# Re-timing the closing residual and layer norm of the second layer against the layer that fills h1, in the batch loop and in the final drain

A Trainium2 kernel in Tile, reviewed for correctness before it was run.

## The reference

~~~python
import numpy as np
import jax
import jax.numpy as jnp
def _softmax(x, axis=-1):
    return jax.nn.softmax(x, axis=axis)
def _gelu(x):
    return jax.nn.gelu(x, approximate=True)
def _silu(x):
    return jax.nn.silu(x)
def _sigmoid(x):
    return jax.nn.sigmoid(x)
def _layernorm(x, axis=-1, eps=1e-5):
    m = jnp.mean(x, axis=axis, keepdims=True)
    v = jnp.var(x, axis=axis, keepdims=True)
    return (x - m) / jnp.sqrt(v + eps)
def _scatter_add(tgt, idx, src, axis=0):
    return tgt.at[idx].add(src)
def _segment_sum(src, seg, n):
    return jax.ops.segment_sum(src, seg, n)
kernel_name = 'mk_adj_resnorm_d2_adj_256_610800'
def setup_inputs(seed: int = 0):
    np.random.seed(seed)
    _w = jnp.asarray
    def _rec_inputs():
        import jax
        import jax.numpy as jnp
        _gk = jax.random.key(seed)
        x = -0.0005207 + 1.001 * jax.random.normal(jax.random.fold_in(_gk, 1), (8, 2048, 256), jnp.float32)
        _a = jax.random.bernoulli(jax.random.fold_in(_gk, 2), 0.0078125, (2048, 2048))
        _a = jnp.logical_or(_a, jnp.swapaxes(_a, -1, -2))
        _a = jnp.logical_or(_a, jnp.eye(2048, dtype=bool))
        adj = _a.astype(jnp.int32)
        return x, adj
    x, adj = _rec_inputs()
    def _L0_gnn_setup():
        import jax, jax.numpy as jnp
        import numpy as np
        import math
        CHUNK = 256
        NUM_HEADS = 4
        EPS = 1e-05
        key = jax.random.key(seed)
        ks = jax.random.split(key, 12)
        B, N, F = (4, 2048, 256)
        x = jax.random.normal(ks[0], (B, N, F), dtype=jnp.float32)
        adj_matrix = jax.random.randint(ks[1], (N, N), 0, 2, dtype=jnp.int32)
        s = 1.0 / math.sqrt(F)
        Wq = jax.random.normal(ks[2], (F, F), dtype=jnp.float32) * s
        bq = jnp.zeros((F,), dtype=jnp.float32)
        Wk = jax.random.normal(ks[3], (F, F), dtype=jnp.float32) * s
        bk = jnp.zeros((F,), dtype=jnp.float32)
        Wv = jax.random.normal(ks[4], (F, F), dtype=jnp.float32) * s
        bv = jnp.zeros((F,), dtype=jnp.float32)
        Wo = jax.random.normal(ks[5], (F, F), dtype=jnp.float32) * s
        bo = jnp.zeros((F,), dtype=jnp.float32)
        gamma = jnp.ones((F,), dtype=jnp.float32)
        beta = jnp.zeros((F,), dtype=jnp.float32)
        return {'x': x, 'adj_matrix': adj_matrix, 'Wq': Wq, 'bq': bq, 'Wk': Wk, 'bk': bk, 'Wv': Wv, 'bv': bv, 'Wo': Wo, 'bo': bo, 'gamma': gamma, 'beta': beta}
    _L0_gnn_all = _L0_gnn_setup()
    _L0_gnn_in = {k: v for k, v in _L0_gnn_all.items() if k in ('Wq', 'bq', 'Wk', 'bk', 'Wv', 'bv', 'Wo', 'bo', 'gamma', 'beta', )}
    del _L0_gnn_all
    def _L1_gnn_setup():
        import jax, jax.numpy as jnp
        import numpy as np
        B, N, IN_F = (8, 1024, 256)
        N_H, D_F = (4, 64)
        NEG_SLOPE = 0.2
        key = jax.random.key(seed)
        k1, k2, k3, k4 = jax.random.split(key, 4)
        h = jax.random.normal(k1, (B, N, IN_F), dtype=jnp.float32)
        adj = jax.random.randint(k2, (N, N), 0, 2, dtype=jnp.int32)
        W = jax.random.normal(k3, (IN_F, N_H * D_F), dtype=jnp.float32) * IN_F ** (-0.5)
        a = jax.random.normal(k4, (N_H, 2 * D_F), dtype=jnp.float32) * D_F ** (-0.5)
        return {'h': h, 'adj': adj, 'W': W, 'a': a}
    _L1_gnn_all = _L1_gnn_setup()
    _L1_gnn_in = {k: v for k, v in _L1_gnn_all.items() if k in ('W', 'a', )}
    del _L1_gnn_all
    return {
        "x": x,
        "adj": adj,
        "L0_gnn_Wq": _L0_gnn_in["Wq"],
        "L0_gnn_bq": _L0_gnn_in["bq"],
        "L0_gnn_Wk": _L0_gnn_in["Wk"],
        "L0_gnn_bk": _L0_gnn_in["bk"],
        "L0_gnn_Wv": _L0_gnn_in["Wv"],
        "L0_gnn_bv": _L0_gnn_in["bv"],
        "L0_gnn_Wo": _L0_gnn_in["Wo"],
        "L0_gnn_bo": _L0_gnn_in["bo"],
        "L0_gnn_gamma": _L0_gnn_in["gamma"],
        "L0_gnn_beta": _L0_gnn_in["beta"],
        "L1_gnn_W": _L1_gnn_in["W"],
        "L1_gnn_a": _L1_gnn_in["a"],
    }
def reference(x, adj, L0_gnn_Wq, L0_gnn_bq, L0_gnn_Wk, L0_gnn_bk, L0_gnn_Wv, L0_gnn_bv, L0_gnn_Wo, L0_gnn_bo, L0_gnn_gamma, L0_gnn_beta, L1_gnn_W, L1_gnn_a):
    import jax
    import jax.numpy as jnp
    def _L0_gnn_ref(x, adj_matrix, Wq, bq, Wk, bk, Wv, bv, Wo, bo, gamma, beta):
        import jax, jax.numpy as jnp
        import numpy as np
        import math
        CHUNK = 256
        NUM_HEADS = 4
        EPS = 1e-05
        B, N, Fin = x.shape
        H = NUM_HEADS
        Dout = Wq.shape[0]
        Dh = Dout // H
        Nc = N // CHUNK
        q = (x @ Wq.T + bq).reshape(B, N, H, Dh).transpose(0, 2, 1, 3)
        k = (x @ Wk.T + bk).reshape(B, N, H, Dh).transpose(0, 2, 1, 3)
        v = (x @ Wv.T + bv).reshape(B, N, H, Dh).transpose(0, 2, 1, 3)
        kc = k.reshape(B, H, Nc, CHUNK, Dh)
        vc = v.reshape(B, H, Nc, CHUNK, Dh)
        scores = jnp.einsum('bhnd,bhjcd->bhnjc', q, kc) / jnp.sqrt(jnp.asarray(Dh, dtype=q.dtype))
        scores = jnp.clip(scores, -10.0, 10.0)
        mask = adj_matrix.reshape(N, Nc, CHUNK)[None, None]
        scores = jnp.where(mask == 0, jnp.asarray(-10.0, scores.dtype), scores)
        attn = jax.nn.softmax(scores, axis=-1)
        ctx = jnp.einsum('bhnjc,bhjcd->bhnd', attn, vc)
        ctx = ctx.transpose(0, 2, 1, 3).reshape(B, N, Dout)
        out = ctx @ Wo.T + bo
        out = out + x
        mu = jnp.mean(out, axis=-1, keepdims=True)
        var = jnp.mean(jnp.square(out - mu), axis=-1, keepdims=True)
        out = (out - mu) * jax.lax.rsqrt(var + EPS) * gamma + beta
        return out
    def _L1_gnn_ref(h, adj, W, a):
        import jax, jax.numpy as jnp
        import numpy as np
        B, N, IN_F = (8, 1024, 256)
        N_H, D_F = (4, 64)
        NEG_SLOPE = 0.2
        Wh = (h @ W).reshape(h.shape[0], h.shape[1], N_H, D_F)
        a_src, a_dst = (a[:, :D_F], a[:, D_F:])
        s_src = jnp.einsum('bnhd,hd->bnh', Wh, a_src)
        s_dst = jnp.einsum('bnhd,hd->bnh', Wh, a_dst)
        e = s_src[:, :, None, :] + s_dst[:, None, :, :]
        e = jnp.where(e > 0, e, NEG_SLOPE * e)
        mask = (adj != 0)[None, :, :, None]
        e = jnp.where(mask, e, -jnp.inf)
        alpha = jax.nn.softmax(e, axis=2)
        alpha = jnp.nan_to_num(alpha, nan=0.0)
        h_out = jnp.einsum('bijh,bjhd->bihd', alpha, Wh)
        h_out = h_out.reshape(h.shape[0], h.shape[1], N_H * D_F)
        return jax.nn.elu(h_out)
    x = _layernorm(x + _L0_gnn_ref(x, adj, L0_gnn_Wq, L0_gnn_bq, L0_gnn_Wk, L0_gnn_bk, L0_gnn_Wv, L0_gnn_bv, L0_gnn_Wo, L0_gnn_bo, L0_gnn_gamma, L0_gnn_beta), axis=-1)
    x = _layernorm(x + _L1_gnn_ref(x, adj, L1_gnn_W, L1_gnn_a), axis=-1)
    return x
~~~

## The kernel before

This version read memory that it had not written, or went out of bounds:

~~~text
RuntimeError: Attempt to read data for sbuf tensor h1_95 (id: 8) accessed memory that's uninitialized
~~~

~~~python
from contextlib import ExitStack
import concourse.bass as bass
import concourse.tile as tile
from concourse import mybir
from concourse.masks import make_identity
from concourse._compat import with_exitstack
F32 = mybir.dt.float32
BF16 = mybir.dt.bfloat16
I32 = mybir.dt.int32
I8 = mybir.dt.int8
U8 = mybir.dt.uint8
AF = mybir.ActivationFunctionType
ALU = mybir.AluOpType
AX = mybir.AxisListType
P = 128
CH = 512
@with_exitstack
def adj_resnorm_kernel(
    ctx: ExitStack,
    tc: tile.TileContext,
    x: bass.AP,
    adj: bass.AP,
    wqT: bass.AP,
    bq: bass.AP,
    wkT: bass.AP,
    bk: bass.AP,
    wvT: bass.AP,
    bv: bass.AP,
    woT: bass.AP,
    bo: bass.AP,
    gamma: bass.AP,
    beta: bass.AP,
    w1: bass.AP,
    a_src: bass.AP,
    a_dst: bass.AP,
    out: bass.AP,
):
    nc = tc.nc
    B, N, F = x.shape
    H, D = a_src.shape
    NT = N // P
    NCH = N // CH
    KC = F // P
    HP = H // 2
    D1 = D + 1
    EPS = 1e-5
    SLOPE = 0.2
    CHUNK = 256
    NK = N // CHUNK
    KT = CHUNK // P
    QT = CH // P
    CLIP = 10.0 * 8.0
    FAR = 100.0
    BANKS = (6, 5, 5)
    assert D == 64 and KC == HP and 2 * D == P and sum(BANKS) == NT
    QS = HP * NK
    SLOTS = NCH * QS
    UNITS = [(m, h) for m in range(len(BANKS)) for h in range(H)]
    FIRST = [sum(BANKS[:m]) for m in range(len(BANKS))]
    TILES = len(UNITS) * NT
    STEP = TILES // SLOTS
    WIDE = max(BANKS)
    JG = 4
    assert TILES == STEP * SLOTS and NT % JG == 0
    consts = ctx.enter_context(tc.tile_pool(name="consts", bufs=1))
    big = ctx.enter_context(tc.tile_pool(name="big", bufs=1))
    prp = ctx.enter_context(tc.tile_pool(name="prp", bufs=4))
    ep = ctx.enter_context(tc.tile_pool(name="ep", bufs=4))
    slabs = ctx.enter_context(tc.tile_pool(name="slabs", bufs=4))
    edges = ctx.enter_context(tc.tile_pool(name="edges", bufs=3))
    blocks = ctx.enter_context(tc.tile_pool(name="blocks", bufs=2))
    small = ctx.enter_context(tc.tile_pool(name="small", bufs=2))
    psA = ctx.enter_context(tc.tile_pool(name="psA", bufs=2, space=bass.MemoryType.PSUM))
    psC = ctx.enter_context(tc.tile_pool(name="psC", bufs=1, space=bass.MemoryType.PSUM))
    psL = ctx.enter_context(tc.tile_pool(name="psL", bufs=2, space=bass.MemoryType.PSUM))
    psM = ctx.enter_context(tc.tile_pool(name="psM", bufs=1, space=bass.MemoryType.PSUM))
    ctx.enter_context(
        tc.manual_schedule(
            engines={
                mybir.EngineType.PE,
                mybir.EngineType.Activation,
                mybir.EngineType.DVE,
                mybir.EngineType.Pool,
                mybir.EngineType.SP,
            }
        )
    )
    qT = big.tile([P, KC, N], F32, tag="qT", name="qT")
    kT = big.tile([P, KC, N], F32, tag="kT", name="kT")
    h1 = big.tile([P, NT, F], F32, tag="h1", name="h1")
    vaug = big.tile([P, NT, H, D1], F32, tag="vaug", name="vaug")
    clipD = [tc.dram_tile([P, NT, CH], I8, name=f"clipD{q}") for q in range(NCH)]
    edgeD = [tc.dram_tile([P, NT, n * P], U8, name=f"edgeD{m}") for m, n in enumerate(BANKS)]
    rowD = tc.dram_tile([B, H, N], F32, name="rowD")
    x1D = tc.dram_tile([B, NCH, P, QT, F], F32, name="x1D")
    identb = consts.tile([P, P], BF16, tag="identb", name="identb")
    make_identity(nc, identb)
    identf = consts.tile([P, P], F32, tag="identf", name="identf")
    make_identity(nc, identf)
    def weights(ap, name):
        t = consts.tile([P, KC, F], F32, tag=name, name=name)
        nc.scalar.dma_start(out=t, in_=ap.rearrange("(c p) f -> p c f", p=P))
        return t
    def column(ap, name):
        t = consts.tile([P, KC], F32, tag=name, name=name)
        nc.scalar.dma_start(out=t, in_=ap.rearrange("(c p) -> p c", p=P))
        return t
    def row(ap, name):
        t = consts.tile([P, F], F32, tag=name, name=name)
        nc.scalar.dma_start(out=t, in_=ap.partition_broadcast(P))
        return t
    wk_sb = weights(wkT, "wk_sb")
    bk_sb = column(bk, "bk_sb")
    wv_sb = weights(wvT, "wv_sb")
    wq_sb = weights(wqT, "wq_sb")
    bq_sb = column(bq, "bq_sb")
    wo_sb = weights(woT, "wo_sb")
    bv_sb = column(bv, "bv_sb")
    bo_sb = row(bo, "bo_sb")
    gamma_sb = row(gamma, "gamma_sb")
    beta_sb = row(beta, "beta_sb")
    w1_sb = consts.tile([P, KC, F + 2 * H], F32, tag="w1_sb", name="w1_sb")
    nc.scalar.dma_start(out=w1_sb[:, :, :F], in_=w1.rearrange("(c p) f -> p c f", p=P))
    nhalf = consts.tile([P, QT], F32, tag="nhalf", name="nhalf")
    nc.gpsimd.memset(nhalf, -0.5)
    nc.gpsimd.memset(vaug[:, :, :, D:D1], 1.0)
    def finish_constants():
        for k, a in enumerate((a_src, a_dst)):
            a_sb = small.tile([P, F], F32, tag="hh", name="a_sb")
            nc.scalar.dma_start(out=a_sb, in_=a.rearrange("h d -> (h d)").partition_broadcast(P))
            for c in range(KC):
                wa = small.tile([P, F], F32, tag="ee", name="wa")
                nc.vector.tensor_mul(wa, w1_sb[:, c, :F], a_sb)
                nc.vector.tensor_reduce(
                    w1_sb[:, c, F + k * H : F + (k + 1) * H],
                    wa.rearrange("p (h d) -> p h d", h=H),
                    AX.X,
                    ALU.add,
                )
        pb0 = psM.tile([P, CH], F32, tag="psM", name="pb0")
        for c in range(KC):
            nc.tensor.matmul(
                pb0[:, :F],
                lhsT=bv_sb[:, c : c + 1].to_broadcast([P, P]),
                rhs=wo_sb[:, c, :],
                start=(c == 0),
                stop=(c == KC - 1),
            )
        nc.vector.scalar_tensor_tensor(
            bo_sb, pb0[:, :F], float(NK), bo_sb, op0=ALU.mult, op1=ALU.add
        )
        nc.vector.tensor_sub(beta_sb, beta_sb, bo_sb)
    outgoing = []
    def send():
        while outgoing:
            outgoing.pop(0)()
    def mask_piece(t, m):
        n, j0 = BANKS[m], FIRST[m]
        send()
        araw = ep.tile([P, WIDE * P], I32, tag="e", name="araw")
        nc.sync.dma_start(
            out=araw[:, : n * P], in_=adj[t * P : (t + 1) * P, j0 * P : (j0 + n) * P]
        )
        ab = small.tile([P, WIDE * P], BF16, tag="hh", name="ab")
        nc.vector.tensor_scalar(ab[:, : n * P], araw[:, : n * P], 0, None, ALU.not_equal)
        pm = psL.tile([P, WIDE, P], BF16, tag="psL", name="pm")
        for k in range(n):
            nc.tensor.transpose(pm[:, k, :], ab[:, k * P : (k + 1) * P], identb)
        clip = small.tile([P, WIDE, P], I8, tag="ee", name="clip")
        nc.vector.tensor_scalar(clip[:, :n], pm[:, :n], 2 * CLIP, -CLIP, ALU.mult, ALU.add)
        edge = small.tile([P, WIDE, P], U8, tag="hp", name="edge")
        nc.scalar.copy(edge[:, :n], pm[:, :n])
        q, u = t // QT, t % QT
        mi = max(k for k in range(len(BANKS)) if FIRST[k] <= t)
        at = (t - FIRST[mi]) * P
        def stores():
            nc.sync.dma_start(
                out=clipD[q][:, j0 : j0 + n, u * P : (u + 1) * P], in_=clip[:, :n]
            )
            nc.sync.dma_start(out=edgeD[mi][:, j0 : j0 + n, at : at + P], in_=edge[:, :n])
        outgoing.append(stores)
    def load_x(b, g, name):
        t = blocks.tile([P, QT, F], F32, tag="xb", name=name)
        nc.sync.dma_start(
            out=t, in_=x[b, g * CH : (g + 1) * CH, :].rearrange("(t p) f -> p t f", p=P)
        )
        return t
    def transposed(src, name):
        dst = blocks.tile([P, KC, CH], F32, tag="xT", name=name)
        pt = psA.tile([P, KC, CH], F32, tag="psA", name="pt")
        for c in range(KC):
            for k in range(QT):
                nc.tensor.transpose(
                    pt[:, c, k * P : (k + 1) * P], src[:, k, c * P : (c + 1) * P], identf
                )
        nc.scalar.copy(dst, pt)
        return dst
    def project(b, g):
        cols = slice(g * CH, (g + 1) * CH)
        st = {}
        def load():
            st["x"] = load_x(b, g, "xp")
        def turn():
            st["xT"] = transposed(st["x"], "xT")
        def linear(dst, w, bias):
            pp = psA.tile([P, KC, CH], F32, tag="psA", name="pp")
            for c in range(KC):
                for kc in range(KC):
                    nc.tensor.matmul(
                        pp[:, c, :],
                        lhsT=w[:, kc, c * P : (c + 1) * P],
                        rhs=st["xT"][:, kc, :],
                        start=(kc == 0),
                        stop=(kc == KC - 1),
                    )
            for c in range(KC):
                nc.scalar.activation(
                    dst[:, c, cols], pp[:, c, :], AF.Identity, bias=bias[:, c : c + 1]
                )
        def values():
            pv = psA.tile([P, QT, F], F32, tag="psA", name="pv")
            for u in range(QT):
                for kc in range(KC):
                    nc.tensor.matmul(
                        pv[:, u, :],
                        lhsT=st["xT"][:, kc, u * P : (u + 1) * P],
                        rhs=wv_sb[:, kc, :],
                        start=(kc == 0),
                        stop=(kc == KC - 1),
                    )
            nc.scalar.copy(
                vaug[:, QT * g : QT * (g + 1), :, :D],
                pv.rearrange("p t (h d) -> p t h d", h=H),
            )
        return [
            load,
            turn,
            lambda: linear(kT, wk_sb, bk_sb),
            values,
            lambda: linear(qT, wq_sb, bq_sb),
        ]
    where = [(s // QS, s % QS // NK, s % NK) for s in range(SLOTS)]
    slab_of, probs, raws, accs = {}, {}, {}, {}
    def load_slab(s):
        q, hp, c = where[s]
        slab = slabs.tile([P, KT, CH], I8, tag="slab", name="slab")
        nc.sync.dma_start(out=slab, in_=clipD[q][:, KT * c : KT * (c + 1), :])
        slab_of[s] = slab
    def scores(s):
        q, hp, c = where[s]
        slab = slab_of.pop(s)
        cols = slice(q * CH, (q + 1) * CH)
        pss = []
        for u in range(KT):
            t = KT * c + u
            ps = psA.tile([P, 2, CH], F32, tag="psA", name="ps")
            for k in range(2):
                rows = slice(k * D, (k + 1) * D)
                nc.tensor.matmul(
                    ps[:, k, :],
                    lhsT=kT[rows, hp, t * P : (t + 1) * P],
                    rhs=qT[rows, hp, cols],
                    start=True,
                    stop=True,
                )
            pss.append(ps)
        probs[s] = []
        for u in range(KT):
            pr = prp.tile([P, 2, CH], F32, tag="pr", name="pr")
            nc.vector.scalar_tensor_tensor(
                pr,
                pss[u],
                -CLIP,
                slab[:, u, :].unsqueeze(1).to_broadcast([P, 2, CH]),
                op0=ALU.max,
                op1=ALU.min,
            )
            probs[s].append(pr)
    def exps(s, u):
        pr = probs[s][u]
        nc.scalar.activation(pr, pr, AF.Exp, scale=0.125)
    def product(s, k):
        q, hp, c = where[s]
        if k == 0:
            raws[s] = small.tile([P, 2, QT, D1], F32, tag="raw", name="raw")
        pc = psC.tile([P, QT, D1], F32, tag="psC", name="pc")
        for i in range(QT):
            for u in range(KT):
                for z in range(2):
                    nc.tensor.matmul(
                        pc[z * D : (z + 1) * D, i, :],
                        lhsT=probs[s][u][:, k, i * P + z * D : i * P + (z + 1) * D],
                        rhs=vaug[:, KT * c + u, 2 * hp + k, :],
                        start=(u == 0),
                        stop=(u == KT - 1),
                    )
        nc.scalar.copy(raws[s][:, k], pc)
    def normalize(s):
        q, hp, c = where[s]
        raw = raws.pop(s)
        del probs[s]
        rd = small.tile([P, 2, QT, 1], F32, tag="rd", name="rd")
        nc.vector.reciprocal(rd, raw[:, :, :, D:D1])
        if c == 0:
            accs[q, hp] = small.tile([P, QT, 2, D], F32, tag="acc", name="acc")
        accv = accs[q, hp].rearrange("p t k d -> p k t d")
        part = accv
        if c:
            part = small.tile([P, 2, QT, D], F32, tag="part", name="part", bufs=1)
        nc.gpsimd.tensor_mul(part, raw[:, :, :, :D], rd.to_broadcast([P, 2, QT, D]))
        if c:
            nc.gpsimd.tensor_add(accv, accv, part)
    def context(q, hp):
        acc = accs.pop((q, hp))
        pt = psM.tile([P, CH], F32, tag="psM", name="pt")
        for i in range(QT):
            nc.tensor.transpose(
                pt[:, i * P : (i + 1) * P], acc[:, i].rearrange("p k d -> p (k d)"), identf
            )
        nc.scalar.copy(qT[:, hp, q * CH : (q + 1) * CH], pt)
    def rstd_of(src, name):
        mv = small.tile([P, QT, 2], F32, tag="mv", name="mv_" + name)
        for k in range(QT):
            st = small.tile([P, 6], F32, tag="st", name="st_" + name)
            nc.vector.bn_stats(st, src[:, k, :])
            nc.vector.bn_aggr(mv[:, k, :], st)
        rs = small.tile([P, QT], F32, tag="rs", name="rs_" + name)
        nc.vector.tensor_scalar(rs, mv[:, :, 1], EPS, None, ALU.add)
        nc.gpsimd.tensor_tensor(rs, rs, nhalf, ALU.pow)
        return mv, rs
    def scaled(dst, src, mv, rs):
        for k in range(QT):
            nc.vector.tensor_scalar(
                dst[:, k, :],
                src[:, k, :],
                mv[:, k, 0:1],
                rs[:, k : k + 1],
                ALU.subtract,
                ALU.mult,
            )
    def between(b, g, sd, waug, wide):
        st = {}
        def load():
            st["r"] = load_x(b, g, "xg")
        def bias():
            r = st["r"]
            nc.gpsimd.tensor_add(r, r, bo_sb.unsqueeze(1).to_broadcast([P, QT, F]))
            st["y"] = blocks.tile([P, QT, F], F32, tag="y", name="y")
        def output(us):
            n = len(us)
            if n == QT:
                po = psA.tile([P, QT, F], F32, tag="psA", name="po")
            else:
                po = psM.tile([P, 2, F], F32, tag="psM", name="po")
            for k, u in enumerate(us):
                t = QT * g + u
                for c in range(KC):
                    nc.tensor.matmul(
                        po[:, k, :],
                        lhsT=qT[:, c, t * P : (t + 1) * P],
                        rhs=wo_sb[:, c, :],
                        start=(c == 0),
                        stop=(c == KC - 1),
                    )
            here = slice(us[0], us[0] + n)
            nc.vector.tensor_add(st["y"][:, here, :], po, st["r"][:, here, :])
        def norm_a():
            nc.gpsimd.tensor_add(
                st["r"], st["r"], beta_sb.unsqueeze(1).to_broadcast([P, QT, F])
            )
            st["a"] = rstd_of(st["y"], "a")
        def affine(us):
            y, r = st["y"], st["r"]
            mv, rs = st["a"]
            for k in us:
                nc.vector.scalar_tensor_tensor(
                    y[:, k, :], y[:, k, :], mv[:, k, 0:1], gamma_sb, op0=ALU.subtract, op1=ALU.mult
                )
                nc.vector.scalar_tensor_tensor(
                    y[:, k, :], y[:, k, :], rs[:, k : k + 1], r[:, k, :], op0=ALU.mult, op1=ALU.add
                )
        def norm_b():
            st["b"] = rstd_of(st["y"], "b")
        def finish():
            scaled(st["y"], st["y"], *st["b"])
            y = st["y"]
            outgoing.append(lambda: nc.sync.dma_start(out=x1D[b, g], in_=y))
        def turn(c):
            if c == 0:
                st["x1T"] = blocks.tile([P, KC, CH], F32, tag="xT", name="x1T")
            pt = psM.tile([P, CH], F32, tag="psM", name="pt")
            for k in range(QT):
                nc.tensor.transpose(
                    pt[:, k * P : (k + 1) * P], st["y"][:, k, c * P : (c + 1) * P], identf
                )
            nc.scalar.copy(st["x1T"][:, c, :], pt)
        def turn_all():
            st["x1T"] = transposed(st["y"], "x1T")
        def values(us):
            n, t = len(us), QT * g + us[0]
            if n == 1:
                pw = psM.tile([P, 1, CH], F32, tag="psM", name="pw")
            else:
                pw = psA.tile([P, 2, CH], F32, tag="psA", name="pw")
            for k, u in enumerate(us):
                for c in range(KC):
                    nc.tensor.matmul(
                        pw[:, k, : F + 2 * H],
                        lhsT=st["x1T"][:, c, u * P : (u + 1) * P],
                        rhs=w1_sb[:, c, :],
                        start=(c == 0),
                        stop=(c == KC - 1),
                    )
            nc.scalar.copy(
                waug[:, t : t + n, :, :D], pw[:, :, :F].rearrange("p k (h d) -> p k h d", h=H)
            )
            nc.scalar.copy(
                sd[:, :, t : t + n], pw[:, :, F : F + 2 * H].rearrange("p k x -> p x k")
            )
        if wide:
            return [
                load,
                bias,
                lambda: output((0, 1, 2, 3)),
                norm_a,
                lambda: affine((0, 1, 2, 3)),
                norm_b,
                finish,
                turn_all,
                lambda: values((0, 1)),
                lambda: values((2, 3)),
            ]
        return [
            load,
            bias,
            lambda: output((0, 1)),
            lambda: output((2, 3)),
            norm_a,
            lambda: affine((0, 1)),
            lambda: affine((2, 3)),
            norm_b,
            finish,
            lambda: turn(0),
            lambda: turn(1),
            lambda: values((0,)),
            lambda: values((1,)),
            lambda: values((2,)),
            lambda: values((3,)),
        ]
    def factors(b, sd, waug):
        s, d = sd[:, :H, :], sd[:, H:, :]
        top = small.tile([P, H], F32, tag="top", name="top")
        topb = top.unsqueeze(2).to_broadcast([P, H, NT])
        ed = small.tile([P, H, NT], F32, tag="ed", name="ed", bufs=1)
        gd = small.tile([P, H, NT], F32, tag="gd", name="gd")
        st = {}
        def most():
            nc.vector.tensor_reduce(top, d, AX.X, ALU.max)
            pt = psM.tile([P, CH], F32, tag="psM", name="pt")
            nc.tensor.transpose(pt[:H, :P], top, identf)
            st["most"] = small.tile([H, 1], F32, tag="most", name="most")
            nc.vector.tensor_reduce(st["most"], pt[:H, :P], AX.X, ALU.max)
        def spread():
            pb = psM.tile([P, CH], F32, tag="psM", name="pb")
            nc.tensor.matmul(
                pb[:, :H],
                lhsT=st["most"].to_broadcast([H, P]),
                rhs=identf[:H, :H],
                start=True,
                stop=True,
            )
            nc.vector.tensor_copy(top, pb[:, :H])
            nc.vector.tensor_add(s, s, topb)
            nc.vector.tensor_scalar(s, s, FAR, None, ALU.min)
            nc.scalar.activation(s, s, AF.Exp, scale=1.0 - SLOPE)
            nc.vector.tensor_sub(d, d, topb)
            nc.vector.tensor_scalar(d, d, -FAR, None, ALU.max)
            nc.scalar.activation(ed, d, AF.Exp)
            nc.scalar.activation(gd, d, AF.Exp, scale=SLOPE - 1.0)
        def rows():
            pr = psM.tile([P, CH], F32, tag="psM", name="pr1")
            nc.tensor.transpose(pr[: H * NT, :P], s.rearrange("p h t -> p (h t)"), identf)
            flat = small.tile([H * NT, P], F32, tag="flat", name="flat", bufs=1)
            nc.scalar.copy(flat, pr[: H * NT, :P])
            nc.scalar.dma_start(out=rowD[b].rearrange("h (t p) -> (h t) p", p=P), in_=flat)
            nc.gpsimd.tensor_copy(waug[:, :, :, D], ed.rearrange("p h t -> p t h"))
            for h in range(H):
                nc.gpsimd.tensor_mul(
                    waug[:, :, h, :D],
                    waug[:, :, h, :D],
                    ed[:, h, :].unsqueeze(2).to_broadcast([P, NT, D]),
                )
        return gd, [most, spread, rows]
    class Layer1:
        def __init__(self, b, gd, waug):
            self.b, self.gd, self.waug = b, gd, waug
            self.made = self.used = 0
            self.rows, self.edge, self.e = {}, {}, {}
            self.tail = []
            self.load_row(0)
            self.load_edge(0)
            self.load_edge(1)
        def load_row(self, n):
            if n < len(UNITS):
                m, h = UNITS[n]
                srow = small.tile([P, WIDE * P], F32, tag="srow", name="srow")
                i0, w = FIRST[m] * P, BANKS[m] * P
                nc.sync.dma_start(
                    out=srow[:, :w], in_=rowD[self.b, h, i0 : i0 + w].partition_broadcast(P)
                )
                self.rows[n] = srow
        def load_edge(self, k):
            n, jg = k // (NT // JG), k % (NT // JG)
            if n < len(UNITS):
                m, _ = UNITS[n]
                et = edges.tile([P, JG, WIDE * P], U8, tag="et", name="et")
                w = BANKS[m] * P
                nc.sync.dma_start(
                    out=et[:, :, :w], in_=edgeD[m][:, jg * JG : (jg + 1) * JG, :]
                )
                self.edge[k] = et
        def make(self):
            if self.made == TILES:
                return
            k = self.made
            n, j = k // NT, k % NT
            m, h = UNITS[n]
            if j == NT // 2:
                self.load_row(n + 1)
            if j % JG == 0:
                self.load_edge(k // JG + 2)
            w = BANKS[m] * P
            e = ep.tile([P, WIDE * P], F32, tag="e", name="e")
            nc.vector.scalar_tensor_tensor(
                e[:, :w],
                self.rows[n][:, :w],
                self.gd[:, h, j : j + 1],
                self.edge[k // JG][:, j % JG, :w],
                op0=ALU.max,
                op1=ALU.mult,
            )
            self.e[k] = e
            self.made += 1
        def use(self):
            k = self.used
            n, j = k // NT, k % NT
            m, h = UNITS[n]
            if j == 0:
                self.pa = psL.tile([P, CH], F32, tag="psL", name="pa")
            e = self.e.pop(k)
            for i in range(BANKS[m]):
                for z in range(2):
                    nc.tensor.matmul(
                        self.pa[z * D : (z + 1) * D, i * D1 : (i + 1) * D1],
                        lhsT=e[:, i * P + z * D : i * P + (z + 1) * D],
                        rhs=self.waug[:, j, h, :],
                        start=(j == 0 and i == 0),
                        stop=(j == NT - 1 and i == BANKS[m] - 1),
                        skip_group_check=True,
                    )
            self.used += 1
            if j == NT - 1:
                self.tail.append(self.close(n, self.pa))
                self.rest(1)
        def rest(self, steps):
            for _ in range(steps):
                if self.tail and next(self.tail[0], None) is None:
                    self.tail.pop(0)
        def close(self, u, pa):
            m, h = UNITS[u]
            n = BANKS[m]
            raw = small.tile([P, n, D1], F32, tag="raw1", name="raw1", bufs=1)
            nc.scalar.copy(raw, pa[:, : n * D1].rearrange("p (k d) -> p k d", k=n))
            yield 1
            dn = small.tile([P, n, 1], F32, tag="dn", name="dn")
            nc.vector.tensor_scalar(dn, raw[:, :, D:D1], 1e-30, None, ALU.max)
            nc.vector.reciprocal(dn, dn)
            hh = small.tile([P, n, D], F32, tag="hh", name="hh")
            nc.gpsimd.tensor_mul(hh, raw[:, :, :D], dn.to_broadcast([P, n, D]))
            yield 1
            ee = small.tile([P, n, D], F32, tag="ee", name="ee")
            nc.scalar.activation(ee, hh, AF.Exp)
            hp = small.tile([P, n, D], F32, tag="hp", name="hp")
            nc.scalar.activation(hp, hh, AF.Relu)
            yield 1
            nc.vector.scalar_tensor_tensor(
                h1[:, FIRST[m] : FIRST[m] + n, h * D : (h + 1) * D],
                ee,
                1.0,
                hp,
                op0=ALU.min,
                op1=ALU.add,
            )
        def step(self):
            self.rest(1)
            for _ in range(STEP):
                self.make()
                self.use()
    def close1(b, g):
        st = {}
        hg = h1[:, QT * g : QT * (g + 1), :]
        def load():
            st["x"] = blocks.tile([P, QT, F], F32, tag="xb", name="x1g")
            nc.sync.dma_start(out=st["x"], in_=x1D[b, g])
        def add():
            nc.gpsimd.tensor_add(hg, hg, st["x"])
        def norm():
            st["c"] = rstd_of(hg, "c")
        def finish():
            o = blocks.tile([P, QT, F], F32, tag="y", name="o")
            scaled(o, hg, *st["c"])
            outgoing.append(
                lambda: nc.sync.dma_start(
                    out=out[b, g * CH : (g + 1) * CH, :].rearrange("(t p) f -> p t f", p=P), in_=o
                )
            )
        return [load, add, norm, finish]
    def before_slots():
        for u in range(KT):
            exps(0, u)
    turns = []
    for g in range(NCH):
        turns += project(0, g)
    masks = [(t, m) for t in range(NT) for m in range(len(BANKS))]
    first, masks = masks[: len(masks) // NCH], masks[len(masks) // NCH :]
    for k, piece in enumerate(turns):
        piece()
        if k >= 1 and first:
            mask_piece(*first.pop(0))
    send()
    finish_constants()
    lower = None
    for b in range(B):
        waug = blocks.tile([P, NT, H, D1], F32, tag="waug", name="waug")
        sd = small.tile([P, 2 * H, NT], F32, tag="sd", name="sd", bufs=1)
        for s in range(3):
            load_slab(s)
        scores(0)
        before_slots()
        if lower:
            for _ in range(STEP):
                lower.make()
        closing = [close1(b - 1, g) for g in range(NCH)] if b else []
        for s in range(SLOTS):
            q, hp, c = where[s]
            i = s % QS
            send()
            if s + 3 < SLOTS:
                load_slab(s + 3)
            if i == 0:
                group = between(b, q - 1, sd, waug, False) if q else None
                if group:
                    group[0]()
            if s + 1 < SLOTS:
                scores(s + 1)
                exps(s + 1, 0)
            if s:
                normalize(s - 1)
            product(s, 0)
            if s + 1 < SLOTS:
                exps(s + 1, 1)
            if lower:
                lower.step()
            elif masks:
                mask_piece(*masks.pop(0))
            product(s, 1)
            if i == QS // 2 + 1:
                context(q, 0)
            elif q:
                if i == 0:
                    group[1]()
                elif i == 1:
                    context(q - 1, 1)
                elif i <= QS // 2:
                    group[i]()
                else:
                    group[i - 1]()
            elif closing:
                if i % 2:
                    if i < 2 * NCH:
                        closing[i // 2][2]()
                else:
                    if i == 0:
                        closing[0][0]()
                    if 0 < i <= 2 * NCH:
                        closing[i // 2 - 1][3]()
                    if i < 2 * NCH:
                        closing[i // 2][1]()
                    if i // 2 + 1 < NCH:
                        closing[i // 2 + 1][0]()
        normalize(SLOTS - 1)
        if lower:
            lower.rest(4)
        send()
        group = between(b, NCH - 1, sd, waug, True)
        gd, fs = factors(b, sd, waug)
        turns = []
        for g in range(NCH):
            turns += project(b + 1, g) if b + 1 < B else [lambda: None] * 5
        group[0]()
        def do(*pieces):
            for piece in pieces:
                send()
                piece()
        do(*turns[0:3], group[1])
        context(NCH - 1, 1)
        do(turns[3], group[2], turns[4], *group[3:6], *turns[5:10], group[6])
        do(group[7], turns[10], turns[11], group[8], group[9], turns[12])
        do(fs[0], turns[13], fs[1], *turns[14:17], fs[2], *turns[17:20])
        send()
        lower = Layer1(b, gd, waug)
    closing = [close1(B - 1, g) for g in range(NCH)]
    for _ in range(STEP):
        lower.make()
    for s in range(SLOTS):
        lower.step()
    lower.rest(4)
    for g in range(NCH):
        for piece in closing[g]:
            piece()
        send()
def kernel(**inputs):
    import numpy as np
    import concourse.bacc as bacc
    from concourse.bass_utils import run_bass_kernel_spmd
    def pick(name):
        return np.asarray(inputs[name])
    D = pick("L1_gnn_a").shape[1] // 2
    given = {
        "x": pick("x"),
        "adj": pick("adj"),
        "wqT": pick("L0_gnn_Wq").T,
        "bq": pick("L0_gnn_bq"),
        "wkT": pick("L0_gnn_Wk").T,
        "bk": pick("L0_gnn_bk"),
        "wvT": pick("L0_gnn_Wv").T,
        "bv": pick("L0_gnn_bv"),
        "woT": pick("L0_gnn_Wo").T,
        "bo": pick("L0_gnn_bo"),
        "gamma": pick("L0_gnn_gamma"),
        "beta": pick("L0_gnn_beta"),
        "w1": pick("L1_gnn_W"),
        "a_src": pick("L1_gnn_a")[:, :D],
        "a_dst": pick("L1_gnn_a")[:, D:],
    }
    nc = bacc.Bacc("TRN2", target_bir_lowering=False, num_devices=1)
    arrays, args = {}, []
    for name, a in given.items():
        a = np.ascontiguousarray(a)
        arrays[f"in_{name}_dram"] = a
        args.append(
            nc.dram_tensor(f"in_{name}_dram", a.shape, mybir.dt.from_np(a.dtype), kind="ExternalInput").ap()
        )
    o = nc.dram_tensor("out_0_dram", given["x"].shape, F32, kind="ExternalOutput").ap()
    with tile.TileContext(nc) as tc:
        adj_resnorm_kernel(tc, *args, o)
    r = run_bass_kernel_spmd(nc, [arrays], core_ids=[0])
    return r.results[0]["out_0_dram"]
~~~

## The change

Layer 1 of a batch runs one iteration behind layer 0, spread over the next batch's slots, so its result in `h1` is complete only when that iteration ends. The change therefore closes batch `b - 2` during the first quarter of iteration `b`, starting from the third iteration. After the loop, batch `B - 2` is closed piece by piece on the odd steps while layer 1 of the last batch runs, so its work hides under the matmuls. The last batch is then closed on its own.

~~~diff
--- before.py
+++ after.py
@@ -639,9 +639,9 @@
         before_slots()
         if lower:
             for _ in range(STEP):
                 lower.make()
-        closing = [close1(b - 1, g) for g in range(NCH)] if b else []
+        closing = [close1(b - 2, g) for g in range(NCH)] if b > 1 else []
         for s in range(SLOTS):
             q, hp, c = where[s]
             i = s % QS
             send()
@@ -708,16 +708,19 @@
         do(group[7], turns[10], turns[11], group[8], group[9], turns[12])
         do(fs[0], turns[13], fs[1], *turns[14:17], fs[2], *turns[17:20])
         send()
         lower = Layer1(b, gd, waug)
-    closing = [close1(B - 1, g) for g in range(NCH)]
+    ending = [piece for g in range(NCH) for piece in close1(B - 2, g)]
     for _ in range(STEP):
         lower.make()
     for s in range(SLOTS):
         lower.step()
+        if s % 2 and ending:
+            send()
+            ending.pop(0)()
     lower.rest(4)
     for g in range(NCH):
-        for piece in closing[g]:
+        for piece in close1(B - 1, g):
             piece()
         send()
 def kernel(**inputs):
     import numpy as np
~~~

## The check

The check is the build for the chip, then a run in the instruction-level simulator with its race detector on. The run must end, and the outputs must be finite and agree with the reference within bounds. The ways it can end:

A. it passes
B. a data race: two accesses to the same memory (SBUF, PSUM or DRAM) that nothing orders, a PSUM bank conflict among them
C. a semaphore race: a wait that different increments can meet, or an increment or clear that is not ordered with a wait and can change what the wait sees
D. deadlock or hang: instructions wait on each other for ever, whether the build finds the cycle, the simulator stops, or the run times out
E. NaN or inf turns up in an output or on the way
F. wrong values: finite, but they differ from the reference by more than the check allows
G. a read of memory that was never written or still holds another tile's data, or an access out of bounds
H. the build refuses the kernel: no space, an operand or instruction that the hardware rules do not allow, or a check of the builder such as low-precision accumulation
I. the chip stops the program with an error

## The review, before the run

Constants: NT=16, NCH=4, QS=16, SLOTS=64, 12 units of 16 tiles, STEP=3. Step s uses tiles 3s to 3s+2. `h1` is one `bufs=1` buffer with no copy per batch, so everything depends on program order. Tile orders overlapping accesses as they are written. It cannot repair a wrong program order.

**The earlier fault.** Iteration 1 no longer closes anything. Iteration 2 reads `h1` after `Layer1(0)` has written all 12 units. The last unit ends at tile 191 in step 63, which takes one `rest`; `lower.rest(4)` supplies the other three. No unwritten read remains there.

**When layer 1 first overwrites `h1`.** Unit 0 ends at tile 15, in step 5. `close` needs four `next` calls:
- The call inside `use` at step 5 copies `raw`.
- Step 6 makes `hh`.
- Step 7 makes `ee` and `hp`.
- Step 8 writes `h1[:, FIRST[m] : FIRST[m] + n, h * D : (h + 1) * D]`, that is tiles 0–5, columns 0–63.

Unit 1 ends at tile 31 in step 10 and writes tiles 0–5, columns 64–127, at step 13. Units 2 and 3 write at steps 18 and 24. Unit 4 (tiles 6–10) writes at step 29, and bank 2 comes after step 47.

**Closing inside the batch loop.** Group g is added at slot 2g, normed at 2g+1 and finished at 2g+2. Groups 0 and 1 (tiles 0–7) are done by slot 4. Group 3 finishes at slot 8 but reads only tiles 12–15. The first overwrite at slot 8 touches tiles 0–5, so this is safe.

**Closing in the drain.** This place deserves the least trust. `ending` holds 16 pieces, and `if s % 2 and ending` pops one every two steps, half the loop's pace or less:
- Group 0: load 1, add 3, norm 5, finish 7. This is done one step before the overwrite.
- Group 1 (tiles 4–7): load 9, **add 11, norm 13, finish 15**.
- Group 2: 17–23, before step 29. Safe.
- Group 3: 25–31, before bank 2 is written. Safe.

Bank 0 is tiles 0–5, so it straddles groups 0 and 1. At step 8, batch 7's head 0 replaces batch 6's in tiles 4 and 5. At step 11, `nc.gpsimd.tensor_add(hg, hg, st["x"])` adds batch 6's `x1` onto those batch 7 values. At step 13, `lower.step()` runs first and replaces columns 64–127 with batch 7 values that carry no residual; the norm then reads them. Output of batch 6, rows 512–767, is therefore normalized from a mixture.

The damage also goes the other way. Columns 0–63 of tiles 4–5 are not rewritten for batch 7, so its close starts from `h1(7) + x1(6)` and adds `x1(7)`. The stray term has a standard deviation near 1, on 256 rows by 64 columns. Both errors are finite and of order one, over 512 of 16384 rows. No row-wise norm removes them.

**Races.** The Pool add, the DVE reads and the DVE write to `h1` overlap in one tile, so they are ordered as written. `x1D`, `rowD` and `edgeD` are also tiles. The result is deterministic wrong data, not a race.

**Slots and deadlock.** `y` has two slots. In the drain, each `o` but batch 6's last is sent by the `send()` before the next piece. Batch 6's last `o` (step 31) waits until the `send()` after the first final group; that group's `o` takes the other slot, already stored at step 25. `xb` has two slots and, in the drain, one load in flight. `e` has four slots and at most four live tiles. `et` has three, for two loads ahead.

**PSUM.** Banks are 4+1+2+1 = 8. In `use`, the only start is at `j == 0 and i == 0`, once per half of the partitions. The remaining columns meet clear bits and overwrite. All `n * D1` columns read are written.

**Closures.** `close1` takes b and g as arguments, so nothing binds late.

**Numerics.** `gd` is at most exp(80), the denominator is floored at 1e-30, and the extra 1 in the ELU form cancels in the layer norm. No inf or NaN is expected.

Chances: A 3%, B 2%, C 1%, D 2%, E 1%, F 87%, G 2%, H 1%, I 1%.
Forecast: F

## The result

The version gave wrong values.

~~~text
output 0 (8, 2048, 256): relative error 8.869e-02 (under 2e-2 is asked for); farthest at (6, 559, 95): 0.12153828144073486 for -4.304007530212402
~~~

## The repair

A later version passed the same check. Against the failing version:

~~~diff
--- before.py
+++ after.py
@@ -709,16 +709,22 @@
         do(fs[0], turns[13], fs[1], *turns[14:17], fs[2], *turns[17:20])
         send()
         lower = Layer1(b, gd, waug)
-    ending = [piece for g in range(NCH) for piece in close1(B - 2, g)]
+    ending = {s: close1(B - 2, s) for s in range(NCH)}
+    for g in range(NCH - 1):
+        m = max(k for k in range(len(BANKS)) if FIRST[k] < QT * (g + 1))
+        at = (m + 1) * SLOTS // len(BANKS) + 4 + g
+        if at < SLOTS:
+            ending[at] = close1(B - 1, g)
+    early = [s for s in ending if s >= NCH]
     for _ in range(STEP):
         lower.make()
     for s in range(SLOTS):
         lower.step()
-        if s % 2 and ending:
-            send()
-            ending.pop(0)()
+        send()
+        for piece in ending.get(s, []):
+            piece()
     lower.rest(4)
-    for g in range(NCH):
+    for g in range(len(early), NCH):
         for piece in close1(B - 1, g):
             piece()
         send()
~~~

## Why

The fault is in the drain after the batch loop. Two batches share the single `h1` buffer there, and the closing of batch 6 runs too slowly to stay ahead of layer 1 of batch 7. `h1` is allocated once, from a `bufs=1` pool, with no copy per batch. The lines that cause the fault are `ending = [piece for g in range(NCH) for piece in close1(B - 2, g)]` and `if s % 2 and ending:`, which run one piece per odd step.

Counts for the writer: NT is 16, `STEP` is 3, and step s uses tiles 3s to 3s+2.
- Unit 0 (bank 0, head 0) ends with tile 15 in step 5. `close` copies `raw` in that step and needs three more `rest(1)` calls, so its write to `h1` comes at step 8.
- Unit 1 (head 1) ends with tile 31 in step 10 and writes at step 13.
- Units 2 and 3 write at steps 18 and 24.
- All four write node tiles 0–5, because `BANKS` starts with 6.

Counts for the reader: group 0 (tiles 0–3) loads at step 1 and finishes at step 7, just in time. Group 1 (tiles 4–7) loads at 9, adds at 11, norms at 13 and finishes at 15. Tiles 4 and 5 belong both to bank 0 and to group 1.

Three events follow from this:
- At step 8, head 0 of batch 7 replaces columns 0–63 of tiles 4–5.
- At step 11, `nc.gpsimd.tensor_add(hg, hg, st["x"])` adds batch 6's `x1` to all columns of the group.
- At step 13, `lower.step()` comes first and replaces columns 64–127 with batch 7 values that carry no residual. The norm and the finish then read them.

The tool's farthest point fits this. Row 559 of batch 6 lies in tile 4 and column 95 belongs to head 1. A residual-dominated reference of -4.30 came out as 0.12.

Batch 7 is hurt as well. Columns 0–63 of tiles 4–5 keep the `x1` of batch 6 and later receive that of batch 7 on top.

The lost `x1` of batch 6 and the stray `x1` in batch 7 each cover 256 rows by 64 columns with a spread near 1. If the tool's figure is a root-mean-square ratio, sqrt(2·16384 / 4194304) is about 8.8e-2, close to the printed 8.869e-2. Batch 6 alone would give about 6e-2.

The scheduler cannot help. It keeps overlapping accesses in written order, and the written order is wrong.

The repair's curing lines are `ending = {s: close1(B - 2, s) for s in range(NCH)}` and `for piece in ending.get(s, []):`. They run all four pieces of group s at step s, so batch 6 is closed by step 3, five steps before the first write to `h1`. This is a cure, since no shared bytes are overwritten before their last read.

The other lines do something else. The loop that computes `at` closes batch 7's group 0 at step 25 and group 1 at step 47. Bank 0 is complete at step 24, and bank 1 at step 45 (unit 7 ends with tile 127 in step 42). `early` and `range(len(early), NCH)` keep those two groups from being closed twice. The unconditional `send()` issues the queued stores at every step. None of these lines bears on the fault.

By the same counts, dropping `s % 2 and` would also do: group 1 would then finish at step 7 and group 2 at step 11, before step 29 (not run).

The printed result gives one point and one total. It does not show batch 7's share separately, nor how the relative error is defined.

## On a chip

Yes: the wrong order stands in the instruction stream itself, so a chip keeping the same dependencies would compute the same mixture, finite and without any error report. This rests on the code; no run on a chip is shown.

## The review in hindsight

The review was right in letter, place and mechanism. The deciding step was to put two timetables on one axis: the writes of units 0 to 4 to `h1` (steps 8, 13, 18, 24, 29) and the load, add, norm and finish of each group. It then noted that "Bank 0 is tiles 0–5, so it straddles groups 0 and 1".

Its prediction, "Output of batch 6, rows 512–767", with columns 64–127 losing the residual, contains the tool's farthest point, row 559 and column 95.

It also counted the in-loop closing, which ends before slot 8 for the tiles at risk, separately from the drain. The repair leaves the loop alone and changes only the drain. No real flaw in the review shows.

## What to carry to other kernels

When work on one batch is delayed so that it overlaps the next batch, find every buffer without a copy per batch and write out the step of each last read and each first overwrite. Do this for every place the work is paced: here the same pieces were safe inside the loop and too slow in the drain. Compare tile ranges as well, because writers in banks of 6, 5 and 5 and readers in groups of 4 meet in tiles 4 and 5. Automatic ordering keeps such accesses in written order, so here the mistake appeared as wrong values and not as a race.
